# A change to a kernel

A Trainium2 kernel in raw Bass. Each change is traced through the code before it is run; then its result is given, and at the end why.

## The inputs

From the reference program:

~~~python
kernel_name = 'mk_gnn_resnorm_d4_gnn_r32_f0b73e'
~~~

The reference program's inputs, by name, type and shape:

~~~text
x: float32 [3125, 128]
src: int32 [100000]
dst: int32 [100000]
edge_attr_32: float32 [100000, 32]
edge_type_9: int32 [100000]
edge_weight: float32 [100000]
L0_gnn_W1: float32 [128, 128]
L0_gnn_b1: float32 [128]
L0_gnn_W2: float32 [128, 128]
L0_gnn_b2: float32 [128]
L1_gnn_Wq: float32 [128, 128]
L1_gnn_bq: float32 [128]
L1_gnn_Wk: float32 [128, 128]
L1_gnn_bk: float32 [128]
L1_gnn_Wv: float32 [128, 128]
L1_gnn_bv: float32 [128]
L1_gnn_We: float32 [32, 128]
L1_gnn_Wskip: float32 [128, 128]
L1_gnn_bskip: float32 [128]
L1_gnn_W1: float32 [128, 128]
L1_gnn_b1: float32 [128]
L1_gnn_W2: float32 [128, 128]
L1_gnn_b2: float32 [128]
L3_gnn_weights: float32 [3, 18, 128, 128]
L3_gnn_biases: float32 [3, 18, 128]
~~~

## The kernel

This version passes the check below. Parts that the changes do not touch are left out, as marked.

~~~python
from contextlib import ExitStack
import numpy as np
import concourse.bass as bass
from concourse import mybir
ALU = mybir.AluOpType
ACT = mybir.ActivationFunctionType
F32 = mybir.dt.float32
I32 = mybir.dt.int32
U16 = mybir.dt.uint16
BF16 = mybir.dt.bfloat16
AX = mybir.AxisListType
P = 128
D = 128
N = 3125
E = 100000
BLOCKS = -(-N // P)
ROWS = BLOCKS * P
TILES = -(-E // P)
EDGES = TILES * P
PAD_NODE = ROWS - 1
CHUNK = 5
# ... lines 22 to 24 left out
GROUP = 8
SLOTS = 64
RING = SLOTS // GROUP
ROUNDS = -(-PAIRS // (2 * GROUP))
PAIRS_PAD = ROUNDS * 2 * GROUP
PAIR_BLOCKS = -(-PAIRS_PAD // P)
PAIR_COLS = PAIR_BLOCKS * P
HEADS = 4
# ... lines 33 to 35 left out
RELATIONS = 9
RW = 2 * RELATIONS * D
HW = RELATIONS * D
PIECE = 3 * D
PIECES = HW // PIECE
REC = 4
NODES = 5
WINDOWS = ROWS // NODES
CHUNK_W = 4
REGIONS = 4
# ... lines 46 to 48 left out
W_WAYS = 4
W_GROUPS = -(-(TILES + WINDOWS - 1) // GROUP)
W_PAIRS = W_GROUPS * GROUP
W_BLOCKS = -(-W_PAIRS // P)
W_COLS = W_BLOCKS * P
SPLIT_BLOCKS = -(-SPLITS // P)
SCAT = 17
SCAT_ROUNDS = TILES // (2 * SCAT)
BIG = 1.0e30
# ... lines 58 to 63 stand in the diff
    spent = []
    def __init__(self, nc, stack):
        self.nc, self.stack = nc, stack
    @classmethod
    def clear(cls, nc):
# ... lines 69 to 71 left out
    def sb(self, name, shape, dt=F32):
        return self.stack.enter_context(self.nc.sbuf_tensor(name, shape, dt))
    def sem(self, name):
        s = self.nc.alloc_semaphore(name)
        Memory.spent.append(s)
        return s
class Chain:
    def __init__(self, eng, sem, start=0):
        self.eng, self.sem, self.start, self.n = eng, sem, start, 0
    def __call__(self, ins):
        self.n += 1
        ins.then_inc(self.sem, 1)
        self.eng.wait_ge(self.sem, self.start + self.n)
def pairs_of(ps, half, width):
    return [ps[:, (half * GROUP // 2 + j // 2) * BANK + (j % 2) * (BANK // 2):][:, 0:width] for j in range(GROUP)]
def load_and_record(nc, S, dram, w):
    with ExitStack() as stack:
        m = Memory(nc, stack)
        raw = {k: m.sb("raw_" + k, [P, TILES], I32) for k in ("src", "dst", "next", "type")}
# ... lines 91 to 95 left out
        filled, loaded, placed = m.sem("filled"), m.sem("loaded"), m.sem("placed")
        consts, packed, counted, summed, flagged = (m.sem(n) for n in (
# ... lines 98 to 100 left out
        listed, located = m.sem("listed"), m.sem("located")
        full = E // TILES
        rest = E - full * TILES
        even = full - full % 16
# ... lines 105 to 108 left out
        def _(pool):
# ... lines 110 to 113 left out
            pool.affine_select(out=S["ident"][:, :], in_=S["ident"][:, :], compare_op=ALU.is_equal, fill=0.0,
                               base=0, pattern=[[-1, P]], channel_multiplier=1).then_inc(placed, 1)
            pool.affine_select(out=S["strict"][:, :], in_=S["strict"][:, :], compare_op=ALU.is_gt, fill=0.0,
                               base=0, pattern=[[1, P]], channel_multiplier=-1).then_inc(placed, 1)
            pool.iota(S["col"][:, :], pattern=[[1, P]], base=0, channel_multiplier=0,
                      allow_small_or_imprecise_dtypes=True).then_inc(placed, 1)
            pool.iota(S["part"][:, :], pattern=[[0, 1]], base=0, channel_multiplier=1,
                      allow_small_or_imprecise_dtypes=True).then_inc(placed, 1)
            pool.wait_ge(placed, 4)
        def edge_list(eng, tile, a, start, done):
# ... lines 124 to 126 left out
            eng.dma_start(tile[full:full + 1, 0:rest - start], a[start + full * TILES:E].rearrange("(p c) -> p c", p=1)).then_inc(done, 16)
# ... lines 128 to 189 left out
            link(dve.tensor_tensor(falls[:, :], raw["dst"][:, :], raw["next"][:, :], ALU.is_gt))
# ... lines 191 to 207 left out
def sort_by_key(nc, S, name, field, keys, shift):
    with ExitStack() as stack:
# ... lines 210 to 215 left out
        at = m.sb(name + "_at", [P, TILES])
# ... lines 217 to 219 left out
        first = m.sb(name + "_first", [P, 1])
        ranked, prefixed, order, again = (m.sem(name + n) for n in ("_ranked", "_prefixed", "_order", "_again"))
        rv = S["rec"][:, :].rearrange("p (c r) -> p c r", r=REC)
        STEPS = 5
# ... lines 224 to 257 left out
def scatter_records(nc, S, name, target, attr_from=None, attr_to=None):
    with ExitStack() as stack:
        m = Memory(nc, stack)
        place = m.sb(name + "_place", [P, 2 * SCAT], I32)
        carry = m.sb(name + "_carry", [P, 2 * SCAT * REC])
        feats = m.sb(name + "_feats", [P, 2 * SCAT * EDGE_DIM]) if attr_from is not None else None
        copied = [m.sem(f"{name}_copied{h}") for h in range(2)]
        sent = [m.sem(f"{name}_sent{h}") for h in range(2)]
        fetched = [m.sem(f"{name}_fetched{h}") for h in range(2)]
        aside = m.sem(name + "_aside")
# ... lines 268 to 324 left out
RECORD_PARTS = {"index": 6, "link": 302, "l0": 70, "m0": 30, "project": 22, "maxima": 82, "weigh": 100, "m1": 42, "l2": 76, "norm": 0}
RECORD_PARTS["norm"] = TILES - sum(RECORD_PARTS.values())
def part_of(stage):
    names = list(RECORD_PARTS)
    first = sum(RECORD_PARTS[n] for n in names[:names.index(stage)])
    return first, first + RECORD_PARTS[stage]
class Stair:
    def __init__(self, m, S, name, per, pair_blocks, outputs, stored=False):
        self.name, self.per, self.blocks, self.outputs, self.stored = name, per, pair_blocks, outputs, stored
# ... lines 334 to 336 left out
        self.rows = m.sb(name + "_rows", [P, pair_blocks, P * REC])
# ... lines 338 to 344 left out
        self.count = m.sb(name + "_count", [P, pair_blocks + SPLIT_BLOCKS])
# ... lines 346 to 354 left out
        self.turned_columns = m.sb(name + "_rowsteps", [self.steps_of, P], I32)
def index_stage(nc, S, dram, tag, node_field, records, specs, send=None):
    with ExitStack() as stack:
# ... lines 358 to 360 left out
        wide = m.sb(tag + "_wide", [P, 2, widest])
        below = m.sb(tag + "_below", [P, TILES])
        ready, spread, tiled, stepped, flipped, listed = (m.sem(tag + n) for n in (
            "_iota", "_spread", "_tiled", "_stepped", "_flipped", "_listed"))
        got = [m.sem(f"{tag}_got{k}") for k in range(len(stairs))]
        order, built, turned, kept, filed, saved = (m.sem(tag + n) for n in (
# ... lines 367 to 411 left out
        def _(dve):
            link = Chain(dve, order)
            def climb_of(s, k):
# ... lines 415 to 430 left out
                steps, held_i, count = s.columns, s.held_i, s.count
# ... lines 432 to 513 left out
def sort_by_block(nc, S, dram):
    DIGITS = ((0, 12, 4096.0), (32, 6, 64.0), (64, 0, 1.0))
    ROWS3 = 96
    PIECES = [(lo, min(lo + BANK, TILES)) for lo in range(0, TILES, BANK)]
    with ExitStack() as stack:
# ... lines 519 to 529 left out
        first = m.sb("sb_first", [ROWS3, 1])
        before = m.sb("sb_before", [ROWS3, 1])
        base_i = m.sb("sb_basei", [ROWS3, TILES], I32)
        digits = m.sb("sb_digits", [ROWS3, TILES], BF16)
        place = m.sb("sb_place", [P, TILES])
# ... lines 535 to 625 left out
def send_records(pool, S, dram, stage):
    first, last = part_of(stage)
# ... lines 628 to 630 left out
def link_nodes(nc, S, dram):
    WHOLE, REST = divmod(W_GROUPS, W_WAYS)
    MAIN = KEYS // 16 * 16
    with ExitStack() as stack:
# ... lines 635 to 643 left out
        evicted, saved = ([m.sem(f"ln_{n}{r}") for r in range(REGIONS)] for n in ("evicted", "saved"))
# ... lines 645 to 647 left out
        def _(pool):
            tiles = dram["attr"].rearrange("(t e) d -> t (e d)", e=P)
            first, last = part_of("link")
# ... lines 651 to 683 left out
        def _(pe):
            pe.wait_ge(blank, 2)
            pe.sem_inc(paired, W_WAYS)
            def group(i, q):
                start = i * (W_WAYS * GROUP) + q * GROUP
                _, slots = nc.values_load_multi_w_load_instructions(
                    steps[0:1, bass.ds(start, GROUP)], engines=[mybir.EngineType.PE], min_val=0,
                    max_val=(CHUNK_W * REGIONS - 1) * 2 * P, skip_runtime_bounds_check_because="window numbers modulo the windows held")
# ... lines 692 to 704 left out
        def _(act):
# ... lines 706 to 709 left out
            with act.Fori(0, SPLITS // REGIONS) as i:
                for r in range(REGIONS):
                    ends = act.value_load(steps[0:1, bass.ds(i * REGIONS + (r + 2 * W_COLS), 1)], min_val=W_WAYS + 1,
                                          max_val=W_PAIRS // GROUP + W_WAYS)
# ... lines 714 to 720 left out
        def _(sp):
            with sp.Fori(0, SPLITS // REGIONS) as i:
                for r in range(REGIONS):
                    sp.wait_ge(evicted[r], i + 1)
                    for lo, hi in ((0, MAIN), (MAIN, KEYS)):
                        for k in range(2):
                            sp.dma_start(dram["linked"][k, bass.ds(i * (REGIONS * CHUNK_W) + r * CHUNK_W, CHUNK_W), lo:hi, :].rearrange("w k s -> k w s"),
                                         out[lo:hi, r, :].rearrange("k (w a s) -> k w a s", a=2, s=P)[:, :, k, :]).then_inc(saved[r], 16)
            for r in range(REGIONS):
                sp.wait_ge(saved[r], 64 * (SPLITS // REGIONS + 1))
def linked_sum(nc, S, dram, tag, which, weights=None, biases=None):
    WAYS = 4
    with ExitStack() as stack:
        m = Memory(nc, stack)
        links = m.sb(tag + "_links", [P, WAYS, ROWS])
        landed = [m.sem(f"{tag}_landed{q}") for q in range(WAYS)]
        degree = m.sb(tag + "_degree", [P, ROWS]) if which == 0 else None
        cleared, summed, copied, counted = (m.sem(f"{tag}_{n}") for n in ("cleared", "summed", "copied", "counted"))
        ps, half = S["ps"], ROWS // 2
        table = dram["linked"][which].rearrange("w (n h) s -> (w n) (h s)", n=NODES)
        block = stack.enter_context(nc.Block())
        def fetch(eng, lo, hi):
            for b in range(BLOCKS):
                if b >= WAYS:
                    eng.wait_ge(summed, b - WAYS + 1)
                    if which == 0:
                        eng.wait_ge(counted, b - WAYS + 1)
                eng.dma_start(links[:, b % WAYS, lo:hi], table[b * P:(b + 1) * P, lo:hi]).then_inc(landed[b % WAYS], 16)
# ... lines 749 to 756 left out
        def _(act):
            fetch(act, half, ROWS)
        @block.tensor
        def _(pe):
            pe.wait_ge(cleared, 1)
            for b in range(BLOCKS):
                pe.wait_ge(landed[b % WAYS], 32 * (b // WAYS + 1))
# ... lines 764 to 767 left out
                last.then_inc(summed, 1)
            if which == 0:
# ... lines 770 to 773 left out
                last.then_inc(summed, 1)
            pe.wait_ge(summed, BLOCKS + (which == 0))
        @block.vector
        def _(dve):
            dve.memset(ps[:, :], 0.0).then_inc(cleared, 1)
            if which == 0:
                dve.memset(degree[:, :], 0.0).then_inc(copied, 1)
                dve.wait_ge(copied, 1)
                for b in range(BLOCKS):
                    dve.wait_ge(landed[b % WAYS], 32 * (b // WAYS + 1))
# ... lines 784 to 786 left out
                dve.wait_ge(summed, BLOCKS + 1)
                dve.tensor_copy(sums[:, :, 0:D], ps[:, 0:BLOCKS * D].rearrange("p (b d) -> p b d", d=D)).then_inc(copied, 1)
                dve.tensor_copy(sums[:, :, D], ps[:, BLOCKS * D:BLOCKS * D + BLOCKS]).then_inc(copied, 1)
                dve.wait_ge(copied, 3)
        @block.gpsimd
        def _(pool):
            send_records(pool, S, dram, tag)
def load_columns(nc, S, eng, name, table, start):
    base = table * PAIR_COLS
    limits = [(BLOCKS - 1) * AW, (BLOCKS - 1) * D, (SLOTS - 1) * D]
    _, values = nc.values_load_multi_w_load_instructions(
# ... lines 798 to 811 stand in the diff
        cleared, numbered = m.sem(tag + "_cleared"), m.sem(tag + "_numbered")
        loc, ps = S[name + "_loc"], S["ps"]
        iota = ps[:, 7 * BANK:7 * BANK + P]
        area = ps[:, 7 * BANK + P:7 * BANK + P + PIECE]
        if back:
            y = m.sb(tag + "_y", [P, 2, HW])
            product, biased = m.sem(tag + "_product"), m.sem(tag + "_biased")
            saved = [m.sem(f"{tag}_saved{k}") for k in range(2)]
            s = Stair(m, S, "src", P, PAIR_BLOCKS, None)
            firsts = m.sb("si_firsts", [1, TILES])
            wide = S["rec"][:, 0:2 * PAIR_COLS].rearrange("p (n c) -> p n c", n=2)
            below = S["rec"][:, 2 * PAIR_COLS:2 * PAIR_COLS + TILES]
            tile_rows = s.rows
            full, rest = divmod(TILES, P)
# ... lines 826 to 836 stand in the diff
            return i * (RING * GROUP) + q * GROUP
# ... lines 838 to 849 stand in the diff
                even = TILES // 16 * 16
                sp.dma_start(firsts[0:1, 0:even].rearrange("o (a b) -> o a b", a=16),
                             by_src[0:even, 0:1].rearrange("(a b) o -> o a b", a=16), allow_slow_non_contiguous=True).then_inc(fetched, 16)
                sp.dma_start(firsts[0:1, even:TILES], by_src[even:TILES, 0:1].rearrange("a o -> o a"),
                             allow_slow_non_contiguous=True).then_inc(fetched, 16)
                sp.wait_ge(fetched, 32)
# ... lines 856 to 878 stand in the diff
                pool.iota(below, pattern=[[P, TILES]], base=0, channel_multiplier=0, allow_small_or_imprecise_dtypes=True).then_inc(ready, 1)
                pool.iota(s.limit[:, :], pattern=[[P * P, s.blocks]], base=P, channel_multiplier=P,
                          allow_small_or_imprecise_dtypes=True).then_inc(ready, 1)
                pool.iota(s.pair[:, :], pattern=[[P, s.blocks]], base=0, channel_multiplier=1,
                          allow_small_or_imprecise_dtypes=True).then_inc(ready, 1)
            for g in range(TILE_GROUPS):
                if back and g == ROWS_AT + RING:
                    pool.wait_ge(tiled, 1)
                    pool.nop(nofuse=True)
                    for c in range(s.blocks):
                        pool.indirect_dma_start(out=s.rows[:, c, :], out_offset=None, in_=by_src,
                                                in_offset=bass.IndirectOffsetOnAxis(ap=s.tile_i[:, c:c + 1], axis=0)).then_inc(got_rows, 16)
                freed = g - RING + 3
                if g >= RING:
# ... lines 893 to 898 stand in the diff
        def _(dve):
            if fresh:
                dve.memset(ps[:, 0:BLOCKS * D], 0.0).then_inc(cleared, 1)
            dve.tensor_copy(iota[:, :], S["col"][:, :]).then_inc(numbered, 1)
            dve.wait_ge(numbered, 1)
            def compare(q, start):
                dve.tensor_tensor(hot[:, q], iota[:, :].unsqueeze(1).to_broadcast([P, GROUP, P]),
                                  loc[:, bass.ds(start, GROUP)].unsqueeze(2).to_broadcast([P, GROUP, P]), ALU.is_equal).then_inc(heated[q], 1)
            def bias(b):
                if b >= 2:
                    dve.wait_ge(saved[b % 2], 16 * (b // 2))
                for k in range(PIECES):
                    dve.wait_ge(product, b * PIECES + k + 1)
                    dve.tensor_tensor(y[:, b % 2, k * PIECE:(k + 1) * PIECE], area,
                                      S["ms_b"][:, HW + k * PIECE:HW + (k + 1) * PIECE], ALU.add).then_inc(biased, 1)
            def climb():
# ... lines 915 to 918 left out
                for c in range(s.blocks):
                    link(dve.tensor_scalar(below, s.climb[:, :], s.limit[:, c:c + 1], 0.0, ALU.is_lt, ALU.add,
                                           accum_out=s.count[:, c:c + 1]))
                link(dve.tensor_scalar(s.tile[:, :], s.count[:, 0:s.blocks], 1.0, 1.0, ALU.max, ALU.subtract))
# ... lines 923 to 925 left out
                link(dve.tensor_scalar_min(s.held[:, :], s.blk[:, :], float(BLOCKS - 1)))
                dve.wait_ge(tiled, 1)
                link(dve.tensor_scalar(s.part_i[:, :], s.tile_i[:, :], SLOTS - 1, None, ALU.bitwise_and))
                link(dve.tensor_copy(s.blk[:, :], s.part_i[:, :]))
                for n, (source, factor) in enumerate(((s.held, AW), (s.held, D), (s.blk, D))):
# ... lines 931 to 936 stand in the diff
                                  ALU.subtract).then_inc(built, 1)
            def rows_named():
                t = tile_rows[:, :, :].rearrange("p b (e r) -> p b e r", r=REC)
                dve.wait_ge(carried, 32)
                dve.scalar_tensor_tensor(w[1][0:rest, full, :], t[0:rest, full, :, 1], float(RELATIONS),
                                         t[0:rest, full, :, 2], ALU.mult, ALU.add).then_inc(packed, 1)
# ... lines 943 to 948 stand in the diff
                    dve.wait_ge(summed[q], i + 1)
# ... lines 950 to 955 stand in the diff
                        dve.wait_ge(flipped, 1)
                        dve.tensor_copy(s.turned_columns[:, :], free[0:s.steps_of, 0:P]).then_inc(listed, 1)
                    if n == LOCAL_AT:
# ... lines 959 to 971 stand in the diff
        @block.tensor
        def _(pe):
            for q in range(WAYS):
                pe.sem_inc(summed[q], 1)
            if fresh:
                pe.wait_ge(cleared, 1)
            def landed_group(i, k, lands, pairs=GROUP):
                q = k % WAYS
                columns = load_columns(nc, S, mybir.EngineType.PE, name, 1, start_of(i, k))
# ... lines 981 to 987 stand in the diff
                last.then_inc(summed[q], 1)
            def lands_in(n):
                return max(0, min(GROUP, TILES - n * GROUP))
            def rows_of(b, n):
                pe.wait_ge(heated[n % WAYS], n // WAYS + 1)
                for k in range(PIECES):
                    if b or k:
                        pe.wait_ge(biased, b * PIECES + k)
                    pe.matmul(area, S["x_t"][:, b * D:(b + 1) * D], S["ms_w"][:, HW + k * PIECE:HW + (k + 1) * PIECE],
                              start=True, stop=True).then_inc(product, 1)
            def flatten(n):
                array, k, lo, hi = flats[n]
                pe.wait_ge(built, k + 1)
                for at in range(lo, hi, P):
                    tall = min(P, hi - at)
                    last = pe.transpose(free[:, at - lo:at - lo + tall], wide[0:tall, k, at:at + P], S["ident"][0:tall, 0:tall])
                last.then_inc(flat, 1)
                pe.wait_ge(placed, n + 1)
            if back:
                for n in range(GROUPS):
                    i, k = divmod(n, RING)
# ... lines 1009 to 1011 left out
                    if n == FLIP_AT:
                        pe.wait_ge(stepped, 1)
                        pe.transpose(free[0:s.steps_of, 0:P], s.columns[:, :], S["ident"][:, :]).then_inc(flipped, 1)
                        pe.wait_ge(listed, 1)
                    if n in flat_at:
                        flatten(flat_at[n])
            else:
                with pe.Fori(0, WHOLE) as i:
                    for k in range(RING):
                        landed_group(i, k, GROUP)
                for n in range(WHOLE * RING, GROUPS):
                    landed_group(WHOLE, n - WHOLE * RING, lands_in(n), size(n))
            for q in range(WAYS):
                pe.wait_ge(summed[q], GROUPS // WAYS + (q < GROUPS % WAYS) + 1)
def layer_norm(dve, link, S, rooted, root_of, t, out_of):
    for b in range(CHUNK):
        last = dve.bn_stats(S["stats"][:, b, :], t[:, b * D:(b + 1) * D])
# ... lines 1029 to 1031 left out
        last = dve.bn_aggr(S["moments"][:, b, :], S["stats"][:, b, :])
# ... lines 1033 to 1037 left out
        last = dve.tensor_scalar(out_of(b), t[:, b * D:(b + 1) * D], S["moments"][:, b, 0:1],
                                 S["rstd"][:, b:b + 1], ALU.subtract, ALU.mult)
# ... lines 1040 to 1042 left out
def mlp_layer(nc, S, dram, tag, first):
    with ExitStack() as stack:
# ... lines 1045 to 1055 left out
        averaged, turned, kept, hidden, active, product, biased, gelued, rooted, order, normed = (
            m.sem(f"{tag}_{n}") for n in ("averaged", "turned", "kept", "hidden", "active", "product", "biased",
# ... lines 1058 to 1142 left out
def mlp_and_linked_sum(nc, S, dram, weights, biases):
    WAYS, WIDE = 4, 4
    cuts = [0] + list(range(1, BLOCKS, WIDE)) + [BLOCKS]
    chunks = list(zip(cuts[:-1], cuts[1:]))
    with ExitStack() as stack:
# ... lines 1148 to 1153 left out
        landed = [m.sem(f"f_landed{q}") for q in range(WAYS)]
        cleared, summed, turned, kept, hidden, active, product, biased, gelued, varied, rooted, order, normed = (
# ... lines 1156 to 1160 left out
        table = dram["linked"][1].rearrange("w (n h) s -> (w n) (h s)", n=NODES)
# ... lines 1162 to 1166 left out
        def rows(name, c):
# ... lines 1168 to 1274 left out
def project(nc, S, dram):
    with ExitStack() as stack:
# ... lines 1277 to 1280 left out
        saved = [m.sem(f"qkv_saved{k}") for k in range(2)]
# ... lines 1282 to 1314 left out
        def _(dve):
            for c in range(CHUNKS):
                if c >= 2:
                    dve.wait_ge(saved[c % 2], (c // 2) * 16)
                for b in range(CHUNK):
                    at = (c * CHUNK + b) * D
# ... lines 1321 to 1335 left out
def scores(nc, S, dram):
    STEP = P // EDGE_DIM
    WAYS = 6
    STEPS = -(-PAIRS // STEP)
    WHOLE, TAIL = divmod(STEPS, WAYS)
    with ExitStack() as stack:
# ... lines 1342 to 1349 left out
        landed, featured, placed, turned, kept, heated, product, added, multiplied, scored, saved = (
            [m.sem(f"sc_{n}{h}") for h in range(WAYS)] for n in ("landed", "featured", "placed", "turned",
            "kept", "heated", "product", "added", "multiplied", "scored", "saved"))
# ... lines 1353 to 1358 left out
        def times(q):
# ... lines 1360 to 1449 left out
        def _(pe):
# ... lines 1451 to 1458 left out
            def step(i, q):
                start = i * (WAYS * STEP) + q * STEP
                _, cols = nc.values_load_multi_w_load_instructions(
                    S["dst_steps"][0:1, bass.ds(start + PAIR_COLS, STEP)], engines=[mybir.EngineType.PE], min_val=0,
                    max_val=(BLOCKS - 1) * D, skip_runtime_bounds_check_because="block numbers are counts of blocks")
# ... lines 1464 to 1486 left out
def softmax_maxima(nc, S, dram):
    L = PAIRS_PAD
    HR = HEADS * PAIR_BLOCKS
    with ExitStack() as stack:
        m = Memory(nc, stack)
        turn = m.sb("mx_turn", [P, HR, P])
        node = m.sb("mx_node", [P, L])
# ... lines 1494 to 1499 left out
        back = m.sb("mx_back", [P, HEADS, L])
# ... lines 1501 to 1508 left out
        turned, kept, stored, loaded, order, asked, told, ready, exped, shared, done = (m.sem("mx_" + n) for n in (
# ... lines 1510 to 1518 left out
        def _(pe):
# ... lines 1520 to 1524 left out
            for way in range(4):
# ... lines 1526 to 1529 left out
                src = cross[:, 0:P] if way % 2 == 0 else cross[:, 1:P + 1]
# ... lines 1531 to 1578 left out
        def _(dve):
# ... lines 1580 to 1601 left out
            def carried(way, turn_back, edge, src, out, none, meet, add):
# ... lines 1603 to 1645 left out
def weigh_values(nc, S, dram):
    WAYS, FACED = 6, 3
    OWN = GROUP - FACED
    GROUPS = -(-PAIRS // GROUP)
    WHOLE, REST = divmod(GROUPS, WAYS)
    with ExitStack() as stack:
# ... lines 1652 to 1654 left out
        landed, summed, heated, weighed = ([m.sem(f"wv_{n}{q}") for q in range(WAYS)] for n in ("landed", "summed", "hot", "weighed"))
# ... lines 1656 to 1661 left out
        def start_of(i, q):
            return i * (WAYS * GROUP) + q * GROUP
# ... lines 1664 to 1729 left out
def residual_norm(nc, S, dram, tag, light, out=None):
    with ExitStack() as stack:
# ... lines 1732 to 1736 left out
        varied, rooted, order, normed, saved = (m.sem(f"{tag}_{n}") for n in ("varied", "rooted", "order", "normed", "saved"))
# ... lines 1738 to 1766 left out
        if out is not None:
            @block.sync
            def _(sp):
                whole, cut = (BLOCKS - 1) * P, BLOCKS // 2
                for lo, hi in ((0, cut), (cut, BLOCKS - 1)):
                    sp.wait_ge(normed, hi)
                    sp.dma_start(out[lo * P:hi * P, :].rearrange("(b p) d -> p b d", p=P),
                                 S["x"][:, lo * D:hi * D].rearrange("p (b d) -> p b d", d=D)).then_inc(saved, 16)
                sp.wait_ge(normed, BLOCKS)
                sp.dma_start(out[whole:N, :], S["x"][0:N - whole, (BLOCKS - 1) * D:]).then_inc(saved, 16)
                sp.wait_ge(saved, 48)
def norm_and_messages(nc, S, dram):
    AREAS = 4
    LISTED_AT, FLAT_AT = 3, 5
    with ExitStack() as stack:
        m = Memory(nc, stack)
        y = m.sb("ms_y", [P, 3, HW])
        wide = m.sb("ms_wide", [P, PAIR_COLS])
        tile_rows = m.sb("ms_tiles", [P, PAIR_BLOCKS, P * REC])
        full, rest = divmod(TILES, P)
        turned, kept, product, biased = (m.sem("ms_" + n) for n in ("turned", "kept", "product", "biased"))
        saved = [m.sem(f"ms_saved{k}") for k in range(3)]
        carried, packed, built, flat, placed = (m.sem("ms_" + k) for k in ("carried", "packed", "built", "flat", "placed"))
# ... lines 1790 to 1799 left out
        def keep_rows(eng, b):
            eng.wait_ge(biased, (b + 1) * PIECES)
            eng.dma_start(dram["y_forward"][b * P:(b + 1) * P, :], y[:, b % 3, :]).then_inc(saved[b % 3], 16)
        @block.sync
        def _(sp):
            sp.dma_start(tile_rows[:, 0:full, :], by_dst[0:full * P, :].rearrange("(c p) r -> p c r", p=P)).then_inc(carried, 16)
            sp.dma_start(tile_rows[0:rest, full, :], by_dst[full * P:TILES, :]).then_inc(carried, 16)
            for b in range(0, BLOCKS, 2):
                keep_rows(sp, b)
            for k in range(3):
                sp.wait_ge(saved[k], 16 * ((BLOCKS + 2 - k) // 3))
# ... lines 1811 to 1814 left out
        def _(act):
            def keep(c):
                act.wait_ge(turned, c + 1)
                act.activation(S["x_t"][:, c * CW:(c + 1) * CW], ps[:, 0:CW], ACT.Copy).then_inc(kept, 1)
# ... lines 1819 to 1822 left out
            take_root(1)
            keep(0)
            for b in range(BLOCKS):
                if b % CHUNK == 0 and b // CHUNK + 2 < CHUNKS:
                    take_root(b // CHUNK + 2)
# ... lines 1828 to 1838 stand in the diff
                pe.wait_ge(normed, (c + 1) * CHUNK)
                if c:
                    pe.wait_ge(kept, c)
                for b in range(CHUNK):
                    last = pe.transpose(ps[:, b * D:(b + 1) * D], S["x"][:, c * CW + b * D:c * CW + (b + 1) * D], S["ident"][:, :])
                last.then_inc(turned, 1)
            def flatten():
                pe.wait_ge(built, 1)
                for lo in range(0, TILES, P):
                    tall = min(P, TILES - lo)
                    last = pe.transpose(flattening[:, lo:lo + tall], wide[0:tall, lo:lo + P], S["ident"][0:tall, 0:tall])
                last.then_inc(flat, 1)
            turn(0)
            pe.wait_ge(S["ms_loaded"], 32)
            for b in range(BLOCKS):
                if b % CHUNK == 0:
                    pe.wait_ge(kept, b // CHUNK + 1)
                for k in range(PIECES):
                    n = b * PIECES + k
                    if n >= AREAS:
                        pe.wait_ge(biased, n - AREAS + 1)
# ... lines 1860 to 1866 left out
        def _(dve):
            def list_rows():
                t = tile_rows[:, :, :].rearrange("p b (e r) -> p b e r", r=REC)
                w = wide[:, :].rearrange("p (b e) -> p b e", e=P)
                dve.wait_ge(carried, 32)
                dve.scalar_tensor_tensor(w[0:rest, full, :], t[0:rest, full, :, 0], float(RELATIONS),
                                         t[0:rest, full, :, 2], ALU.mult, ALU.add).then_inc(packed, 1)
                dve.wait_ge(packed, 1)
                dve.scalar_tensor_tensor(w[:, 0:full, :], t[:, 0:full, :, 0], float(RELATIONS),
                                         t[:, 0:full, :, 2], ALU.mult, ALU.add).then_inc(built, 1)
# ... lines 1877 to 1889 left out
            def back(c):
# ... lines 1891 to 1901 left out
            for b in range(BLOCKS):
# ... lines 1903 to 1906 left out
                if b >= 3:
                    dve.wait_ge(saved[b % 3], 16 * (b // 3))
                for k in range(PIECES):
                    n = b * PIECES + k
                    dve.wait_ge(product, n + 1)
                    dve.tensor_tensor(y[:, b % 3, k * PIECE:(k + 1) * PIECE], area(n),
                                      S["ms_b"][:, k * PIECE:(k + 1) * PIECE], ALU.add).then_inc(biased, 1)
                if b == LISTED_AT:
                    list_rows()
            dve.wait_ge(biased, BLOCKS * PIECES)
            dve.wait_ge(normed, BLOCKS)
            dve.wait_ge(built, 1)
def gnn_kernel(nc, ins, out):
    def scratch(name, shape, dt=F32):
        return nc.dram_tensor(name, shape, dt, kind="Internal").ap()
    dram = {
        "rec_by_dst": scratch("rec_by_dst", [EDGES, REC]), "rec_by_src": scratch("rec_by_src", [EDGES, REC]),
        "attr": scratch("attr", [EDGES, EDGE_DIM]), "attr_given": scratch("attr_given", [EDGES, EDGE_DIM]),
        "attr_pairs": scratch("attr_pairs", [PAIR_COLS, P, EDGE_DIM]),
        "linked": scratch("linked", [2, WINDOWS, KEYS, P]), "loc": scratch("loc", [PAIR_COLS, P]),
        "node": scratch("node", [PAIR_COLS * P + P]), "src_firsts": scratch("src_firsts", [TILES]), "kv": scratch("kv", [ROWS, 2 * D]),
# ... lines 1928 to 1931 left out
    with ExitStack() as stack:
        m = Memory(nc, stack)
        S = {
            "ident": m.sb("ident", [P, P]), "strict": m.sb("strict", [P, P]), "ones": m.sb("ones", [P, P]),
            "col": m.sb("col", [P, P]), "part": m.sb("part", [P, 1]), "flag": m.sb("flag_i", [1, 1], I32),
            "x": m.sb("x_rows", [P, BLOCKS * D]),
            "dst_loc": m.sb("dst_loc", [P, PAIR_COLS]), "d_src": m.sb("d_src", [P, PAIR_COLS], I32),
            "dst_steps": m.sb("dst_steps", [1, 3 * PAIR_COLS], I32),
            "w_l0": m.sb("w_l0", [P, 2 * D]), "w_qkvs": m.sb("w_qkvs", [P, 4 * D]), "w_l1": m.sb("w_l1", [P, 2, D]),
            "w_e": m.sb("w_e", [P, 4 * D]), "b_col": m.sb("b_col", [P, 2]), "b_row": m.sb("b_row", [P, 6 * D]),
            "rec": m.sb("rec", [P, TILES * REC]), "pos": m.sb("pos", [P, TILES], I32),
# ... lines 1943 to 1945 left out
        with ExitStack() as first:
            f = Memory(nc, first)
# ... lines 1948 to 1951 left out
            unsorted = nc.values_load(S["flag"][0:1, 0:1], min_val=0, max_val=EDGES)
            with nc.If(unsorted > 0):
                for eng in (nc.gpsimd, nc.scalar, nc.tensor, nc.vector, nc.sync):
                    eng.nop(nofuse=True)
                sort_by_key(nc, S, "bydst", 1, ROWS, 0)
                scatter_records(nc, S, "bydst", dram["rec_by_dst"], dram["attr_given"], dram["attr"])
                reload_records(nc, S, dram)
            with ExitStack() as joined:
# ... lines 1960 to 1963 left out
                S["win_steps"] = j.sb("win_steps", [1, (2 * W_BLOCKS + SPLIT_BLOCKS) * P], I32)
                S["dst_tile"] = j.sb("pair_tiles", [P, PAIR_BLOCKS], I32)
                index_stage(nc, S, dram, "ix", 1, dram["rec_by_dst"],
                            [("win", NODES, W_BLOCKS, [(S["win_lo"], "low"), (S["win_key"], "key"), (S["win_w"], "weight")]),
                             ("dst", P, PAIR_BLOCKS, [(S["dst_loc"], "local"), (S["d_src"], "source")], True)],
                            send="index")
# ... lines 1970 to 1983 left out
        Memory.clear(nc)
        tables = [dram[k].rearrange("n (r d) -> (n r) d", d=D) for k in ("y_forward", "y_back")]
        with ExitStack() as last:
            r = Memory(nc, last)
# ... lines 1988 to 2001 stand in the diff
        "L1_gnn_bskip", "L1_gnn_W1", "L1_gnn_b1", "L1_gnn_W2", "L1_gnn_b2", "L3_gnn_weights", "L3_gnn_biases"]
def kernel(**inputs):
    import numpy as _np
    import concourse.bacc as _bacc
# ... lines 2006 to 2009 left out
    for name in _INS:
        a = _np.ascontiguousarray(inputs[name])
        arrays[f"in_{name}_dram"] = a
        aps[name] = nc.dram_tensor(f"in_{name}_dram", a.shape, _mybir.dt.from_np(a.dtype), kind="ExternalInput").ap()
    out = nc.dram_tensor("out_0_dram", (N, D), F32, kind="ExternalOutput").ap()
# ... lines 2015 to 2017 left out
~~~

## The check

Each version is built for the chip and then run in the instruction-level simulator with its race detector on. The run must end, and the outputs must be finite and agree with the reference within bounds. A version can fail by a data race, a semaphore race, a deadlock, NaN or inf, wrong values, a read of memory that it has not written, or a refusal by the build. The simulator fills memory that was never written with NaN and refuses most reads of bytes that still belong to an earlier tile.

## Change 1, to the kernel above

~~~diff
--- before.py
+++ after.py
@@ -58,6 +58,7 @@
 NOWHERE = 2 * EDGES
 EPS = 1e-5
 BANK = 512
+HELPED = 6
 assert 2 * GROUP * (RING - 4) >= BLOCKS - 1 + GROUP and PAIRS_PAD % 24 == 0 and PAIRS_PAD + 2 * GROUP <= PAIR_COLS and BLOCKS % CHUNK == 0 and TILES % (2 * SCAT) == 0
 assert ROWS % NODES == 0 and KEYS <= P and SPLITS % REGIONS == 0 and REGIONS * REGION <= 8 * BANK and CHUNK_W * (REGIONS - 1) >= GROUP
 class Memory:
@@ -798,14 +799,20 @@
         S[name + "_steps"][0:1, bass.ds(start + base, GROUP)], engines=[eng], min_val=0, max_val=limits[table],
         skip_runtime_bounds_check_because="counts of blocks and tiles, capped when they were made")
     return values
-def gather_sum(nc, S, dram, tag, name, table, index, fresh=True, back=False):
+def gather_sum(nc, S, dram, tag, name, table, index, rows, fresh=True, back=False):
     width, WAYS = D, 4
     GROUPS = -(-PAIRS // GROUP)
     TILE_GROUPS = -(-TILES // GROUP)
     WHOLE, REST = divmod(GROUPS, RING)
+    HELPERS = {"act": RING // 2 - 1, "sp": RING - 1}
+    QUARTER = P // 4
+    assert WHOLE % 2 == 0 and SLOTS * 2 == P and WHOLE * SLOTS <= HELPED * P
     with ExitStack() as stack:
         m = Memory(nc, stack)
         got = m.sb(tag + "_got", [P, SLOTS * D])
+        aside = {e: m.sb(f"{tag}_aside_{e}", [P, 2 * D]) for e in HELPERS}
+        fetched_rows = {e: [m.sem(f"{tag}_rows_{e}{h}") for h in range(2)] for e in HELPERS}
+        handed = {e: m.sem(f"{tag}_handed_{e}") for e in HELPERS}
         hot = m.sb(tag + "_hot", [P, WAYS, GROUP, P])
         landed = [m.sem(f"{tag}_landed{q}") for q in range(RING)]
         summed, heated = ([m.sem(f"{tag}_{n}{q}") for q in range(WAYS)] for n in ("summed", "hot"))
@@ -826,11 +833,12 @@
             fetched, stored, carried, ready, climbing, tiled, got_rows, stepped, flipped, listed, order, packed, built, flat, placed, filed = (
                 m.sem("si_" + k) for k in ("fetched", "stored", "carried", "ready", "climbing", "tiled", "gotrows", "stepped", "flipped",
                                            "listed", "order", "packed", "built", "flat", "placed", "filed"))
+            copied = m.sem("si_copied")
             by_src = dram["rec_by_src"].rearrange("(t e) r -> t (e r)", e=P)
             free = ps[:, 6 * BANK + P:7 * BANK]
             flats = [(array, k, lo, min(lo + 3 * P, cols)) for k, (array, cols) in enumerate(((S["src_loc"], PAIR_COLS), (S["s_msg"], TILES)))
                      for lo in range(0, cols, 3 * P)]
-            CLIMB_AT, ROWS_AT, FLIP_AT, LOCAL_AT, NAMED_AT, ROWS_BEFORE = 3, 8, 6, 24, 30, 8
+            CLIMB_AT, ROWS_AT, FLIP_AT, LOCAL_AT, NAMED_AT = 3, 8, 5, 24, 36
             flat_at = {(LOCAL_AT, NAMED_AT)[f[1]] + 2 + f[2] // (3 * P): k for k, f in enumerate(flats)}
         block = stack.enter_context(nc.Block())
         def start_of(i, q):
@@ -838,12 +846,51 @@
         beside = {(15 * b) // 4: b for b in range(BLOCKS)} if back else {}
         def size(n):
             return min(GROUP, PAIRS - n * GROUP)
-        def keep_rows(eng, k, first, last):
-            for b in range(first + k, last, 2):
-                eng.wait_ge(biased, (b + 1) * PIECES)
-                eng.dma_start(dram["y_back"][b * P:(b + 1) * P, :], y[:, k, :]).then_inc(saved[k], 16)
-            if last == BLOCKS:
-                eng.wait_ge(saved[k], 16 * ((BLOCKS + 1 - k) // 2))
+        def helper_of(n):
+            return [e for e, k in HELPERS.items() if n < WHOLE * RING and n % RING == k]
+        def tile_of(e, k):
+            return k * SLOTS + HELPERS[e] * GROUP + GROUP - 1
+        helped = {tile_of(e, k) for e in HELPERS for k in range(WHOLE)}
+        def fetch_rows(eng, e, kind, i, h, lo, hi):
+            p = tile_of(e, h)
+            for at in range(lo, hi, GROUP):
+                _, named = nc.values_load_multi_w_load_instructions(
+                    rows[p:p + 1, bass.ds(i * P + at, GROUP)], engines=[kind], min_val=0, max_val=ROWS * RELATIONS - 1,
+                    skip_runtime_bounds_check_because="row numbers are node times relations plus type")
+                for j in range(GROUP):
+                    eng.dma_start(aside[e][at + j:at + j + 1, h * D:(h + 1) * D],
+                                  table[bass.ds(named[j], 1), :]).then_inc(fetched_rows[e][h], 16)
+        def rows_and_tables(eng, e, kind, k):
+            stored = 0
+            for n in range(4 * WHOLE):
+                i, h = divmod(n // 4, 2)
+                while (stored * 2 + k < BLOCKS and (15 * (2 * stored + k)) // 8 + 2 <= n
+                       and (15 * (2 * stored + k)) // 4 + 1 < n // 4 * RING + HELPERS[e]):
+                    keep_rows(eng, k, 2 * stored + k)
+                    stored += 1
+                if e == "sp" and n == 6:
+                    eng.wait_ge(listed, 1)
+                    eng.dma_start(S["src_steps"][0:1, :].rearrange("o (c p) -> o c p", p=P), s.turned_columns[:, :]).then_inc(filed, 16)
+                if e == "sp" and n == 14:
+                    eng.wait_ge(built, 1)
+                    eng.dma_start(tile_rows[:, 0:full, :], by_src[0:full * P, :].rearrange("(c p) r -> p c r", p=P)).then_inc(carried, 16)
+                    eng.dma_start(tile_rows[0:rest, full, :], by_src[full * P:TILES, :]).then_inc(carried, 16)
+                if n % 4 == 0 and n >= 8:
+                    eng.wait_ge(handed[e], n // 4 - 1)
+                fetch_rows(eng, e, kind, i, h, n % 4 * QUARTER, (n % 4 + 1) * QUARTER)
+            for b in range(2 * stored + k, BLOCKS, 2):
+                keep_rows(eng, k, b)
+            eng.wait_ge(saved[k], 16 * ((BLOCKS + 1 - k) // 2))
+        def rows_alone(eng, e, kind):
+            for h in range(2):
+                fetch_rows(eng, e, kind, 0, h, 0, P)
+            with eng.Fori(1, WHOLE // 2) as i:
+                for h in range(2):
+                    eng.wait_ge(handed[e], i * 2 + (h - 1))
+                    fetch_rows(eng, e, kind, i, h, 0, P)
+        def keep_rows(eng, k, b):
+            eng.wait_ge(biased, (b + 1) * PIECES)
+            eng.dma_start(dram["y_back"][b * P:(b + 1) * P, :], y[:, k, :]).then_inc(saved[k], 16)
         @block.sync
         def _(sp):
             if back:
@@ -856,23 +903,16 @@
                 sp.dma_start(dram["src_firsts"].rearrange("(a n) -> a n", a=1), firsts[:, :]).then_inc(stored, 16)
                 sp.wait_ge(stored, 16)
                 sp.dma_start(s.climb[:, :], dram["src_firsts"].rearrange("(a n) -> a n", a=1).to_broadcast([P, TILES])).then_inc(climbing, 16)
-                keep_rows(sp, 0, 0, ROWS_BEFORE)
-                sp.wait_ge(listed, 1)
-                sp.dma_start(S["src_steps"][0:1, :].rearrange("o (c p) -> o c p", p=P), s.turned_columns[:, :]).then_inc(filed, 16)
-                sp.wait_ge(built, 1)
-                sp.dma_start(tile_rows[:, 0:full, :], by_src[0:full * P, :].rearrange("(c p) r -> p c r", p=P)).then_inc(carried, 16)
-                sp.dma_start(tile_rows[0:rest, full, :], by_src[full * P:TILES, :]).then_inc(carried, 16)
-                keep_rows(sp, 0, ROWS_BEFORE, BLOCKS)
+                rows_and_tables(sp, "sp", mybir.EngineType.SP, 0)
                 sp.wait_ge(filed, 16)
+            else:
+                rows_alone(sp, "sp", mybir.EngineType.SP)
         @block.scalar
         def _(act):
             if back:
-                keep_rows(act, 1, 0, ROWS_BEFORE)
-                for n, (array, k, lo, hi) in enumerate(flats):
-                    act.wait_ge(flat, n + 1)
-                    act.activation(array[:, lo:hi], free[:, 0:hi - lo], ACT.Copy).then_inc(placed, 1)
-                keep_rows(act, 1, ROWS_BEFORE, BLOCKS)
-                act.wait_ge(placed, len(flats))
+                rows_and_tables(act, "act", mybir.EngineType.Activation, 1)
+            else:
+                rows_alone(act, "act", mybir.EngineType.Activation)
         @block.gpsimd
         def _(pool):
             if back:
@@ -893,6 +933,8 @@
                     pool.wait_ge(summed[freed % WAYS], freed // WAYS + 2)
                     pool.nop(nofuse=True)
                 for c in range(g * GROUP, min((g + 1) * GROUP, TILES)):
+                    if c in helped:
+                        continue
                     pool.indirect_dma_start(out=got[:, (c % SLOTS) * D:(c % SLOTS + 1) * D], out_offset=None, in_=table,
                                             in_offset=bass.IndirectOffsetOnAxis(ap=index[:, c:c + 1], axis=0)).then_inc(landed[g % RING], 16)
         @block.vector
@@ -931,6 +973,14 @@
                     link(dve.tensor_scalar_mul(s.columns[:, n * s.blocks:(n + 1) * s.blocks], source[:, :], float(factor)))
                 dve.engine_nop().then_inc(stepped, 1)
             w = [wide[:, k, :].rearrange("p (b e) -> p b e", e=P) for k in range(2)] if back else None
+            def hand(e, h, count):
+                at = tile_of(e, 0) * D
+                dve.wait_ge(fetched_rows[e][h], count)
+                dve.tensor_copy(got[:, at:at + D], aside[e][:, h * D:(h + 1) * D]).then_inc(handed[e], 1)
+            def place(n):
+                array, k, lo, hi = flats[n]
+                dve.wait_ge(flat, n + 1)
+                dve.tensor_copy(array[:, lo:hi], free[:, 0:hi - lo]).then_inc(placed, 1)
             def locals_of():
                 dve.wait_ge(got_rows, 16 * s.blocks)
                 dve.tensor_tensor(w[0], s.fields[:, :, :, 0], s.base[:, :].unsqueeze(2).to_broadcast([P, s.blocks, P]),
@@ -943,6 +993,8 @@
                 dve.wait_ge(packed, 1)
                 dve.scalar_tensor_tensor(w[1][:, 0:full, :], t[:, 0:full, :, 1], float(RELATIONS),
                                          t[:, 0:full, :, 2], ALU.mult, ALU.add).then_inc(built, 1)
+                dve.wait_ge(built, 2)
+                dve.tensor_copy(S["s_rows"][:, :], wide[:, 1, 0:HELPED * P]).then_inc(copied, 1)
             if back:
                 for n in range(GROUPS):
                     i, q = divmod(n, WAYS)
@@ -950,6 +1002,11 @@
                     compare(q, n * GROUP)
                     if n - 1 in beside:
                         bias(beside[n - 1])
+                    for e in helper_of(n):
+                        k = n // RING
+                        hand(e, k % 2, (k // 2 + 1) * (16 * P))
+                    if n - 1 in flat_at:
+                        place(flat_at[n - 1])
                     if n == CLIMB_AT:
                         climb()
                     if n == FLIP_AT + 1:
@@ -959,13 +1016,16 @@
                         locals_of()
                     if n == NAMED_AT:
                         rows_named()
-                dve.wait_ge(built, 2)
+                dve.wait_ge(copied, 1)
                 dve.wait_ge(listed, 1)
+                dve.wait_ge(placed, len(flats))
             else:
-                with dve.Fori(0, WHOLE) as i:
-                    for k in range(RING):
-                        dve.wait_ge(summed[k % WAYS], i * (RING // WAYS) + (k // WAYS + 1))
-                        compare(k % WAYS, start_of(i, k))
+                with dve.Fori(0, WHOLE // 2) as i:
+                    for k in range(2 * RING):
+                        dve.wait_ge(summed[k % WAYS], i * (2 * RING // WAYS) + (k // WAYS + 1))
+                        compare(k % WAYS, i * (2 * RING * GROUP) + k * GROUP)
+                        for e in helper_of(k):
+                            hand(e, k // RING, (i + 1) * (16 * P))
                 for k in range(REST):
                     dve.wait_ge(summed[k % WAYS], (WHOLE * RING + k) // WAYS + 1)
                     compare(k % WAYS, start_of(WHOLE, k))
@@ -981,7 +1041,10 @@
                 slots = load_columns(nc, S, mybir.EngineType.PE, name, 2, start_of(i, k))
                 pe.wait_ge(heated[q], i * (RING // WAYS) + (k // WAYS + 1))
                 if lands:
-                    pe.wait_ge(landed[k], i * (16 * GROUP) + 16 * lands)
+                    own = k in HELPERS.values()
+                    pe.wait_ge(landed[k], i * (16 * (GROUP - own)) + 16 * (lands - own))
+                    for e in helper_of(k):
+                        pe.wait_ge(handed[e], i + 1)
                 for j in range(pairs):
                     last = pe.matmul(ps[:, bass.ds(columns[j], width)], hot[:, q, j, :], got[:, bass.ds(slots[j], width)],
                                      start=False, stop=True, skip_group_check=True)
@@ -1828,11 +1891,13 @@
                 if b % CHUNK == 1 and b + CHUNK < BLOCKS:
                     keep(b // CHUNK + 1)
                 if b == FLAT_AT:
+                    act.wait_ge(built, 1)
+                    act.activation(S["d_rows"][:, :], wide[:, 0:HELPED * P], ACT.Copy).then_inc(placed, 1)
                     act.wait_ge(flat, 1)
                     act.activation(S["d_msg"][:, :], flattening, ACT.Copy).then_inc(placed, 1)
                 if b % 2:
                     keep_rows(act, b)
-            act.wait_ge(placed, 1)
+            act.wait_ge(placed, 2)
         @block.tensor
         def _(pe):
             def turn(c):
@@ -1988,14 +2053,15 @@
             S["src_loc"] = r.sb("src_loc", [P, PAIR_COLS])
             S["d_msg"], S["s_msg"] = (r.sb(n, [P, TILES], I32) for n in ("d_msg", "s_msg"))
             S["src_steps"] = r.sb("src_steps", [1, 3 * PAIR_COLS], I32)
+            S["d_rows"], S["s_rows"] = (r.sb(n, [P, HELPED * P], I32) for n in ("d_rows", "s_rows"))
             with ExitStack() as third:
                 t = Memory(nc, third)
                 S["ms_w"], S["ms_b"], S["x_t"] = (t.sb("ms_" + n, [P, width]) for n, width in (("w", RW), ("b", RW), ("xT", ROWS)))
                 S["ms_loaded"] = t.sem("ms_loaded")
                 mlp_and_linked_sum(nc, S, dram, ins["L3_gnn_weights"], ins["L3_gnn_biases"])
                 norm_and_messages(nc, S, dram)
-                gather_sum(nc, S, dram, "g3", "dst", tables[0], S["d_msg"], back=True)
-            gather_sum(nc, S, dram, "g4", "src", tables[1], S["s_msg"], fresh=False)
+                gather_sum(nc, S, dram, "g3", "dst", tables[0], S["d_msg"], S["d_rows"], back=True)
+            gather_sum(nc, S, dram, "g4", "src", tables[1], S["s_msg"], S["s_rows"], fresh=False)
         residual_norm(nc, S, dram, "n3", False, out=out)
 _INS = ["x", "src", "dst", "edge_attr_32", "edge_type_9", "edge_weight", "L0_gnn_W1", "L0_gnn_b1", "L0_gnn_W2", "L0_gnn_b2",
         "L1_gnn_Wq", "L1_gnn_bq", "L1_gnn_Wk", "L1_gnn_bk", "L1_gnn_Wv", "L1_gnn_bv", "L1_gnn_We", "L1_gnn_Wskip",
~~~

### Trace

1. Hunks in order.
- `HELPED = 6`.
- `gather_sum` gains `rows`, two `aside` buffers of [P, 256], four `fetched_rows` semaphores and two `handed`.
- New semaphore `copied`; `FLIP_AT` 6→5, `NAMED_AT` 30→36.
- New helper functions fetch rows by plain DMA on SP and ACT, interleaved with `keep_rows`.
- SP and ACT bodies are replaced; `placed` moves from ACT to DVE.
- Pool skips `helped` tiles.
- DVE gains `hand`, `place` and an `s_rows` copy, and its loop becomes `Fori(0, WHOLE // 2)`.
- PE `landed` counts change and a `handed` wait is added.
- `norm_and_messages` writes `d_rows`; `placed` ends at 2.
- `d_rows` and `s_rows`, [P, 768] I32, are allocated.

2. Numbers. TILES = 782, BLOCKS = 25, TILE_GROUPS = 98. The line defining PAIRS is left out. `PAIRS_PAD % 24 == 0` and the pair counting fit TILES+BLOCKS-1 = 806, which gives GROUPS 101, WHOLE 12, REST 5. The new assert then holds: 12 is even, 64*2 = 128, 768 <= 768.

3. Do the row numbers match the tiles? `tile_of` gives 31+64k (act) and 63+64k (sp). For k = 2i+h the load reads partition `tile_of(e, h)`, columns i*128+at. `wide` holds tile b*128+p at partition p, block b. k=0: tile 31 at block 0; k=5: tile 351 = 2*128+95, i=2, h=1; k=11, sp: 767 = 5*128+127. All match. Element e lands on partition e of `aside`, as the indirect gather places it. The largest value is 3199*9+8 = 28799, equal to `max_val`.

4. Are the rows written before they are read? `d_rows`: ACT waits `built` 1, set by the list operation over blocks 0 to 5, exactly the 768 columns copied; ACT's final `placed` 2 holds it inside the block. `s_rows`: DVE waits `built` 2 (one from `locals_of`, one from `rows_named`) and copies `wide[:, 1, 0:768]`; `dve.wait_ge(copied, 1)` closes it before g4. Both are fp32 to int32 in SBUF, as `d_msg` also converts.

5. Semaphore counts on `fetched_rows`: 128 DMAs of 16 give 2048 per tile. `hand` waits (k//2+1)*2048. Could a later fetch of the same half fill the count? Fetch k first waits `handed >= k-1`, hence hand k-2, which itself waited for the full count. In `rows_alone` i=1, h=0 waits 1 and k=2 needs hand 0; i=5, h=1 waits 10 and k=11 needs hands 0..9. The same wait protects `aside` from overwrite.

6. `landed` counts. Pool drops one of eight increments in groups with k = 3 or 7 for rounds 0..11. PE waits i*112+112 there, and i*128+128 elsewhere. Tail groups 96 and 97 have k = 0 and 1: 8 and 6 tiles, unchanged. Group 99 (k=3) has `lands` 0, so the missing helper is never awaited.

7. Does `hand` overwrite a slot still being read? A tile is used by pairs at most 24 later. Tile 31 reaches pair 55, group 6. Hand 1 runs in DVE step 11, after the wait for group 7. Tile 63 reaches pair 87, group 10; its next hand is in step 15, after group 11. TensorE completes matmuls in order. On the other side tile 31 can first appear in group 3, where PE waits `handed >= i+1`. In the loop form, k=11 gives half 1, count (i+1)*2048, and the summed wait is i*4+3: correct.

8. Deadlock among helper, DVE and PE in g3. DVE does bias(b) at step 15b//4+1 and hand k at 8k+H. A helper waits for `biased` only where that step is below the hand step of the fetch it is about to issue. SP: b=0 at n=2 (step 1 < 7), b=2 at n=5 (8 < 15), b=4 at n=9 (16 < 23), b=6 at n=13 (23 < 31). ACT: b=1 at n=4 (4 < 11), b=3 at n=8 (12 < 19), b=5 at n=12 (19 < 27). Each wait needs only DVE steps whose hands are already issued. Conversely bias(b) needs keep b-2: bias(6), step 23, needs keep 4 at SP n=9, which lies behind `handed >= 1`, step 7. Bias(5), step 19, needs keep 3 at ACT n=8, before its `handed` wait. End: b=23 at ACT n=45, b=24 at SP n=47 (91 < 95). Clear.

9. SP's other waits. n=6 waits `listed`, DVE step 6, while SP's first tile is complete for step 7. n=14 waits `built` 1 from step 24; SP's k=2 tile (hand at 23) was issued by n=11 and k=3 is needed only at 31. `carried` is then ready for `rows_named` in step 36. `tile_rows` is overwritten only after `locals_of` has signalled `built`.

10. Flip and place. PE in step 5 waits `stepped`, which climb gives in DVE step 3; besides `flipped`, DVE step 6 needs group 2 only. Flats sit at 26, 27, 28 and 38, 39, 40; DVE places one step later. In step 27 DVE also runs bias(7) and hand(act, 3) before `place`. The order of `rows_of` in PE is in lines left out; the printed tail puts `flatten` last, so the products come first. The hand needs ACT's k=3, not a later PE group. `flatten` 3 needs `built` 2, step 36 < 38.

11. PSUM. `free` is bank 6 columns 128 up; DVE reads it after `flat` while PE sits in `wait_ge(placed, n + 1)`, or `listed` for the flip. `iota` and `area` are in bank 7. A transpose clears bits in bank 6, shared with block 24's accumulator. Would a partial sum be lost? In g3 by destination, block 24 arrives near tile 757, far after group 40, onto memset zeros. Overwrite equals add there.

12. End of g3: each helper waits for all its `saved` increments (13 and 12), so y_back is complete for g4. ACT no longer needs `placed`; DVE waits all six.

13. Space and legality. Growth is 6144 bytes for the two row arrays plus 2048 for `aside`. Printed g3 buffers sum to roughly 197,000 bytes of about 208 KiB; several allocations are left out, so the total cannot be formed. The added semaphores, seven in g3 and six more in g4, are few. Single-row DMAs have matching [1, 128] shapes and dtype. Register-addressed loads from partitions 31 to 127 are new; the Trainium skill does not say anything against them.

14. Weighing. No fault was found. The riskiest new access is the DVE write into `got` slots 31 and 63 beside PE reads, closed by the `summed` wait four groups back and PE's `handed` wait. What remains is unseen SBUF use and builder limits. The forecast is that the version passes.

Verdict before the run: it passes the check (chance of passing: 77 in 100).

### Result

The version passed the check. It also gave the right result on a Trainium2 chip.

## Why change 1 passed

A near version deadlocked:

~~~text
DeadlockException: Deadlock detected!
simulate(): machine quiescent with 5 timeline(s) still parked — deadlock:
  The program has branches, so an instruction said to be still to come may never run.
  Core 0: PE is stuck at I-67805 (FusedRegOps, just before kernel.py:1049): g3_handed_act (Sem139) is 12 and must be >= 13. Everything found on this core that adds to it has run; DVE I-40523 (TensorCopy, kernel.py:979) is the last in program order.
[cut]
~~~

From that version to this one:

~~~diff
--- before.py
+++ after.py
@@ -1044,6 +1044,6 @@
                     own = k in HELPERS.values()
                     pe.wait_ge(landed[k], i * (16 * (GROUP - own)) + 16 * (lands - own))
-                for e in helper_of(k):
-                    pe.wait_ge(handed[e], i + 1)
+                    for e in helper_of(k):
+                        pe.wait_ge(handed[e], i + 1)
                 for j in range(pairs):
                     last = pe.matmul(ps[:, bass.ds(columns[j], width)], hot[:, q, j, :], got[:, bass.ds(slots[j], width)],
~~~

The easiest place to break is the tail of g3's PE loop. g3's own call stands in lines left out, after `i, k = divmod(n, RING)`; g4's tail call is printed as `landed_group(WHOLE, n - WHOLE * RING, lands_in(n), size(n))`. `landed_group` takes k, not n, so `helper_of(k)` names a helper for k = 3 in every round. The tail has i = WHOLE = 12.

Group 99 has k = 3, and `lands_in(99)` is max(0, min(8, 782 - 792)) = 0. DVE calls `hand` under `helper_of(n)` with `n < WHOLE * RING`, that is n below 96. This gives 12 increments of `handed["act"]`, for rounds 0 to 11. A thirteenth never comes.

In the passing version the loop `for e in helper_of(k): pe.wait_ge(handed[e], i + 1)` stands inside `if lands:`, so group 99 skips it. The other tail groups with tiles, 96 and 97, have k = 0 and 1, which name no helper.

The near version had the same loop outside `if lands:`. Its message says `g3_handed_act` "is 12 and must be >= 13", that all adders have run, and that the last is a DVE TensorCopy, the one in `hand`. This is exactly i + 1 = 13 at k = 3. The rule comes from the code and the message: a wait must not ask for more increments than its producer gives.

The trace in hindsight. The forecast was right. Step 6 decided it: "Group 99 (k=3) has `lands` 0, so the missing helper is never awaited."

Step 11's "near tile 757" is a guess about the inputs: evenly spread destinations put block 24 from edge 98,304, tile 768. Either is far past group 40.

Step 2 took PAIRS from a left-out line; the message's 13 confirms WHOLE = 12 and a tail reaching k = 3. Step 10 rested on left-out lines for the order of `rows_of` in PE, and step 13's "roughly 197,000" on a total that cannot be formed. The pass settles the space and the register-addressed loads from high partitions, on the simulator and on the chip.

To carry over. When a change hands part of a ring's loads to another producer that stops at the whole rounds, count its increments against each consumer wait in the tail rounds, above all where a group has pairs but no new tiles.
